# A change to a kernel

A Trainium2 kernel in raw Bass. Each change is traced through the code before it is run; then its result is given, and at the end why.

## The kernel

This version passes the check below. Parts that the changes do not touch are left out, as marked.

~~~python
from contextlib import ExitStack
import concourse.bass as bass
from concourse import mybir
ALU = mybir.AluOpType
ACT = mybir.ActivationFunctionType
AX = mybir.AxisListType
F32 = mybir.dt.float32
I16 = mybir.dt.int16
U16 = mybir.dt.uint16
U32 = mybir.dt.uint32
P = 128
SEQ = 64
D = 128
PAIR = P // SEQ
EPS = 1e-5
EXPERTS = 8
GROUP = 4
GCOLS = GROUP * P
DUO = 2
H0, HD0 = 8, 64
INNER = H0 * HD0
HPAIRS = H0 // 2
VW = HD0 + 1
# ... lines 24 to 32 left out
C_IDENT, C_COS, C_SIN, C_IOTA, C_MASK8, C_CAUSAL, C_MHALF, C_HEAD, C_ONES = \
    0, 128, 192, 256, 264, 272, 336, 340, 342
C_END = C_ONES + 128
class Tile:
    def __init__(self, idx, par):
        self.idx, self.par = idx, par
    def has(self, k):
        return not isinstance(self.idx, int) or self.idx >= k
    def back(self, k):
        return Tile(self.idx - k, (self.par - k) % 2)
class Signal:
    def __init__(self, sem, per=1, base=0):
        self.sem, self.per, self.base = sem, per, base
# ... lines 46 to 52 left out
    def at(self, t):
        return self.sems[t.par]
# ... lines 55 to 57 left out
        for sem in self.sems:
            eng.wait_ge(sem, self.base + n // 2 * 16 * self.per)
def steps(eng, n, lead, lag, body):
    def fixed(s):
        body(lambda k: Tile(s + k, (s + k) % 2) if 0 <= s + k < n else None)
    first = (lag + 3) // 2 * 2
    end = first + (n - lead - first) // 2 * 2
    if end - first < 4:
        for s in range(-lead, n + lag):
            fixed(s)
        return
    for s in range(-lead, first):
        fixed(s)
    with eng.Fori(first // 2, end // 2) as i:
        for u in range(2):
            body(lambda k, u=u: Tile(i * 2 + (u + k), (u + k) % 2))
    for s in range(end, n + lag):
        fixed(s)
class Kit:
    def __init__(self, nc, ctx, args, out):
        self.nc, self.ctx, self.a, self.out = nc, ctx, args, out
        self.T = args["x"].shape[0] // PAIR
        self.psum = ctx.enter_context(nc.psum_tensor("banks", [P, 8, 512], F32))
        self.x = self.sb("x_tiles", [P, self.T, D])
        self.konst = self.sb("konst", [P, C_END])
        self.arena = self.sb("arena", [P, 30720])
        self.taken, self.fronts, self.sems, self.counted = 0, {}, {}, {}
        self.ident = self.konst[:, C_IDENT:C_IDENT + P]
        self.st = self.sb("bn_parts", [P, GROUP, 2, 6])
        self.mv = self.sb("mean_var", [P, GROUP, 2, 2])
        self.ve = self.sb("var_eps", [P, GROUP, 2])
        self.rstd = self.sb("rstd", [P, GROUP, 2])
        self.xh = self.sb("xhat", [P, GROUP, D])
# ... lines 91 to 93 left out
        self.ctxT_dram = nc.dram_tensor("ctxT_scratch", [self.T, P, P], F32, kind="Internal").ap()
# ... lines 95 to 97 left out
    def sb(self, name, shape, dt=F32):
        return self.ctx.enter_context(self.nc.sbuf_tensor(name, shape, dt))
    def sem(self, name):
        return self.ctx.enter_context(self.nc.semaphore(name))
# ... lines 102 to 105 left out
    def sig(self, n, name, per=1):
        sem, base = self.shared_sem(name)
        self.counted[name] = base + per * n
        return Signal(sem, per, base)
    def sigs(self, n, names):
        return {name: self.sig(n, name, per) for name, per in names.items()}
    def transfers(self, n, name, per=1):
        (even, base), (odd, _) = (self.shared_sem(name + side) for side in ("_even", "_odd"))
        for side in ("_even", "_odd"):
            self.counted[name + side] = base + n // 2 * 16 * per
        return Transfers(even, odd, base, per)
    def stage_memory(self):
        self.taken = 0
    def take(self, cols):
        a = self.arena[:, self.taken:self.taken + cols]
        self.taken += cols
        assert self.taken <= 30720, self.taken
        return a
# ... lines 124 to 127 left out
    def hold(self, eng):
        eng.sem_inc(self.gate_pass, 1)
def tile_stats(k, f, dve, t, slot):
    dve.bn_stats(k.st[:, slot, 0, :], k.x[:, t.idx, :]).then_inc(f["stats"].sem, 1)
    dve.wait_ge(*f["stats"](t))
    k.hold(dve)
    dve.bn_aggr(k.mv[:, slot, 0, :], k.st[:, slot, 0, :]).then_inc(f["aggr"].sem, 1)
# ... lines 135 to 138 left out
                       EPS * EPS if twice else EPS, ALU.mult, ALU.add).then_inc(f["vareps"].sem, 1)
    pool.wait_ge(*f["vareps"](t))
    pool.tensor_tensor(k.rstd[:, slot, 0:1], k.ve[:, slot, 0:1], k.konst[:, C_MHALF:C_MHALF + 1],
                       ALU.pow).then_inc(f["rstd_ready"].sem, 1)
def tile_xhat(k, f, dve, t, slot, out=None):
    dve.wait_ge(*f["rstd_ready"](t))
    dve.tensor_scalar(k.xh[:, slot, :] if out is None else out, k.x[:, t.idx, :], k.mv[:, slot, 0, 0:1],
                      k.rstd[:, slot, 0:1], ALU.subtract, ALU.mult).then_inc(f["xhat_ready"].sem, 1)
# ... lines 147 to 153 left out
    nc, a, ps = k.nc, k.a, k.psum
# ... lines 155 to 171 left out
    k.A = [sb("A2", [P, D]), sb("A3", [P, D])]
    k.B = [sb("B2", [P, D]), sb("B3", [P, D])]
    k.bqk, k.bout = sb("bqk", [P, 1]), sb("bout", [P, D])
# ... lines 175 to 229 left out
        for dst, src in loads[0::2]:
# ... lines 231 to 237 left out
        for dst, src in loads[1::2]:
# ... lines 239 to 244 left out
        for dst, src in ((k.wfc1[:, :], ps[:, 0, :]), (k.wpr1[:, :, :].rearrange("p c d -> p (c d)"), ps[:, 1, :]),
                         (woT, ps[:, 2, 0:D]), (k.wg0[:, :], ps[:, 2, 2 * D:2 * D + EXPERTS]),
                         (k.b1c[:, :], ps[:, 2, 3 * D:3 * D + CHUNKS2])):
# ... lines 248 to 262 left out
        for dst, src in ((k.wq0, wq_raw), (k.wk0, wk_raw)):
# ... lines 264 to 269 left out
        dve.tensor_reduce(q_max, q_raw, AX.X, ALU.max, apply_absolute_value=True).then_inc(dequant, 1)
# ... lines 271 to 318 left out
    return dict(sync=sync, scalar=scalar, vector=vector, tensor=tensor)
def attention0(k, no):
    nc, ps, T = k.nc, k.psum, k.T
# ... lines 322 to 324 left out
    two = lambda n: [k.take(n) for _ in range(2)]
# ... lines 326 to 332 left out
    V = [v.rearrange("p (b h e) -> p b h e", b=PAIR, e=VW) for v in two(PAIR * H0 * VW)]
    mx = k.take(PAIR * HPAIRS)
    prob = k.take(PAIR * 512).rearrange("p (b n) -> p b n", b=PAIR)
    probT = k.take(PAIR * 512).rearrange("p (b c n) -> p b c n", b=PAIR, c=HPAIRS)
    rec = k.take(H0)
    on = k.take(INNER)
# ... lines 339 to 344 left out
    preset = k.sem("L0_preset")
    ctx_dram = k.a["ctx_1024"].rearrange("(t b) s d -> t (b s) d", b=PAIR)
# ... lines 347 to 350 left out
        def body(at):
            if t := at(3):
                if t.has(2):
                    sp.wait_ge(*f["xT_psum"](t.back(2)))
                sp.dma_start(cin[t.par], ctx_dram[t.idx]).then_inc(ctx_loaded.at(t), 16)
            if t := at(1):
                sp.wait_ge(*s["z_ready"](t))
                sp.dma_start(k.z1T_dram[t.idx], z1o[t.par]).then_inc(k.z1T_stored.at(t), 16)
                sp.wait_ge(*s["ctxT_sb"](t))
                sp.dma_start(k.ctxT_dram[t.idx], cto[t.par]).then_inc(k.ctxT_stored.at(t), 16)
                sp.wait_ge(*s["kc"](t))
                if t.has(1):
                    sp.wait_ge(*s["ksin"](t.back(1)))
                for to, of in ((slice(0, 64), slice(64, P)), (slice(64, P), slice(0, 64))):
                    sp.dma_start(kr[to, :], kc[of, :]).then_inc(swapped.at(t), 16)
        steps(sp, T, 3, 1, body)
    def gpsimd(pool):
# ... lines 368 to 371 left out
        def body(at):
            if t := at(2):
                sl = t.par
                pool.wait_ge(*f["aggr"](t))
                k.hold(pool)
                pool.tensor_scalar(k.ve[:, sl, 0:1], k.mv[:, sl, 0, 1:2], 1.0 + EPS, EPS * EPS, ALU.mult, ALU.add)
                pool.tensor_scalar(k.ve[:, sl, 1:2], k.mv[:, sl, 1, 1:2], 1.0, EPS, ALU.mult, ALU.add)\
                    .then_inc(f["vareps"].sem, 1)
                pool.wait_ge(*f["vareps"](t))
                pool.tensor_tensor(k.rstd[:, sl, :], k.ve[:, sl, :],
                                   k.konst[:, C_MHALF:C_MHALF + 2], ALU.pow).then_inc(f["rstd_ready"].sem, 1)
# ... lines 383 to 395 left out
                    mm.then_inc(s["s_psum"].sem, 1)
# ... lines 397 to 417 left out
                mm.then_inc(s["q_psum"].sem, 1)
# ... lines 419 to 427 left out
                pe.transpose(ps[:, 4, 2 * P:3 * P], cin[t.par], k.ident).then_inc(f["xT_psum"].sem, 1)
# ... lines 429 to 433 left out
                mm.then_inc(s["out_psum"].sem, 1)
# ... lines 435 to 442 left out
                    mm.then_inc(s["pt_psum"].sem, 1)
# ... lines 444 to 452 left out
                    mm.then_inc(s["v_psum"].sem, 1)
# ... lines 454 to 465 left out
    def vector(dve):
        k.ready(dve)
        def body(at):
            if t := at(2):
                sl = t.par
# ... lines 471 to 473 left out
                dve.bn_stats(k.st[:, sl, 0, :], k.x[:, t.idx, :]).then_inc(f["stats"].sem, 1)
# ... lines 475 to 477 left out
                dve.bn_aggr(k.mv[:, sl, 0, :], k.st[:, sl, 0, :]).then_inc(f["aggr"].sem, 1)
# ... lines 479 to 481 left out
                dve.reciprocal(rec.rearrange("p (k h) -> p k h", k=2), heads[:, :, :, HD0]).then_inc(s["recip"].sem, 1)
# ... lines 483 to 491 left out
                    dve.tensor_reduce(m, sc, AX.X, ALU.max).then_inc(s["smax"].sem, 1)
# ... lines 493 to 495 left out
                        .then_inc(s["sshift"].sem, 1)
            if t := at(2):
                sl = t.par
# ... lines 499 to 507 left out
            if t := at(2):
                sl = t.par
# ... lines 510 to 520 left out
                    .then_inc(f["x_updated"].sem, 1)
# ... lines 522 to 542 left out
                    act.activation(prob[:, b], prob[:, b], ACT.Exp, scale=HD0 ** -0.5).then_inc(s["prob"].sem, 1)
# ... lines 544 to 566 left out
                        .then_inc(s["pt_sb"].sem, 1)
# ... lines 568 to 571 left out
                                   ACT.Copy).then_inc(s["v_sb"].sem, 1)
        steps(act, T, 2, 1, body)
    return dict(sync=sync, gpsimd=gpsimd, tensor=tensor, vector=vector, scalar=scalar)
def sub(g, j):
    return Tile(g.idx * GROUP + j, j % 2)
# ... lines 577 to 601 left out
def group_front(k, f, xTg, bank, twice=False):
    def dve_stats(dve, g, j):
        dve.bn_stats(k.st[:, j, 0, :], k.x[:, sub(g, j).idx, :]).then_inc(f["stats"].sem, 1)
# ... lines 605 to 608 left out
            dve.bn_aggr(k.mv[:, j, 0, :], k.st[:, j, 0, :]).then_inc(f["aggr"].sem, 1)
# ... lines 610 to 619 left out
    dve_part.stats, dve_part.aggr, dve_part.xhat = dve_stats, dve_aggr, dve_xhat
# ... lines 621 to 625 left out
                           EPS * EPS if twice else EPS, ALU.mult, ALU.add).then_inc(f["vareps"].sem, GROUP)
        pool.wait_ge(*f["vareps"](last))
        pool.tensor_tensor(k.rstd[:, :, 0], k.ve[:, :, 0], k.konst[:, C_MHALF:C_MHALF + GROUP],
                           ALU.pow).then_inc(f["rstd_ready"].sem, GROUP)
# ... lines 630 to 635 left out
        mm.then_inc(f["xT_psum"].sem, 1)
    def act_part(act, g):
        act.wait_ge(*f["xT_psum"](g))
        act.activation(xTg[g.par], k.psum[:, bank, :], ACT.Copy).then_inc(f["xT_sb"].sem, 1)
# ... lines 640 to 644 left out
class Combine:
# ... lines 646 to 651 left out
    def scalar(self, act, g, j, coef, bank):
        s, t = self.s, sub(g, j)
        act.wait_ge(*s["y_psum"](t))
        if t.has(2):
            act.wait_ge(*s["summed"](t.back(2), 1))
        for i, e in enumerate(self.experts[1]):
            act.activation(self.scaled[t.par][:, i * D:(i + 1) * D], self.k.psum[:, bank, i * D:(i + 1) * D],
                           ACT.Copy, scale=coef[:, j, e:e + 1]).then_inc(s["scaled"].sem, 1)
# ... lines 660 to 671 left out
    def vector(self, dve, g, j, coef, bank):
        s, t = self.s, sub(g, j)
        x, half = self.k.x[:, t.idx, :], self.half[t.par]
        def add(i, into, base):
# ... lines 676 to 689 left out
        dve.tensor_tensor(x, x, half, ALU.add).then_inc(self.f["x_updated"].sem, 1)
def experts0(k, no):
    ps, G = k.psum, k.T // GROUP
# ... lines 693 to 703 left out
    d_front, p_front, t_front, a_front = group_front(k, f, xTg, 0)
    wide = [P, GROUP, EXPERTS]
    def gpsimd(pool):
        def body(at):
            if g := at(2):
                p_front(pool, g)
            if g := at(0):
                for j in range(GROUP):
                    combine.gpsimd(pool, g, j)
# ... lines 713 to 763 left out
        def body(at):
            if g := at(2):
                for j in range(GROUP):
                    d_front.stats(dve, g, j)
                d_front.aggr(dve, g)
            def tile(j):
                if g := at(0):
                    combine.vector(dve, g, j, coef[g.par], 2 + j)
            if g := at(1):
                top_two(g)
            tile(0)
            if g := at(2):
                for j in range(GROUP):
                    d_front.xhat(dve, g, j)
            tile(1)
            if g := at(1):
                coefficients(g)
            tile(2)
            tile(3)
        steps(dve, G, 2, 0, body)
    def scalar(act):
        def body(at):
            for j in range(GROUP):
                if g := at(0):
                    if j == 0:
                        act.wait_ge(*s["coef"](g))
                    combine.scalar(act, g, j, coef[g.par], 6 + j % 2)
                if j == 0 and (g := at(1)):
                    act.wait_ge(*s["gap"](g))
                    act.activation(e, gap, ACT.Exp).then_inc(s["e"].sem, 1)
            if g := at(2):
                a_front(act, g)
        steps(act, G, 2, 0, body)
    return dict(gpsimd=gpsimd, tensor=tensor, vector=vector, scalar=scalar)
def attention1(k, no):
    ps, T = k.psum, k.T
# ... lines 800 to 802 left out
    two = lambda n: [k.take(n) for _ in range(2)]
    HALF = H1 // 2
# ... lines 805 to 810 left out
    mx = k.take(H1).rearrange("p (n h) -> p n h", n=2)
    prob = [v.rearrange("p (n h i) -> p n h i", n=2, h=HALF) for v in two(H1 * SEQ)]
    probT = k.take(H1 * SEQ).rearrange("p (n i) -> p n i", n=2)
    rec = k.take(H1)
    on, oT = k.take(D), k.take(D)
# ... lines 816 to 819 left out
    preset = k.sem("A1_preset")
    def sync(sp):
        def body(at):
            if t := at(3):
                if t.has(2):
                    sp.wait_ge(*s["vq_psum"](t.back(2)))
                for u in range(2):
                    sp.dma_start(zs[t.par][:, :, u, :], k.z1T_dram[t.idx].rearrange("p (b i) -> p b i", b=PAIR))\
                        .then_inc(loads[u].at(t), 16)
# ... lines 829 to 838 left out
        def body(at):
            if t := at(3):
                tile_rstd(k, f, pool, t, t.par, True)
# ... lines 842 to 850 left out
                        .then_inc(s["s_psum"].sem, 1)
            if t := at(-2):
                pe.wait_ge(*s["ot_sb"](t))
                pe.matmul(ps[:, 0, D:2 * D], oT, k.w1a[:, 3, :], start=True, stop=True).then_inc(s["out_psum"].sem, 1)
# ... lines 855 to 904 left out
    def vector(dve):
# ... lines 906 to 914 left out
        def body(at):
# ... lines 916 to 932 left out
            if t := at(-2):
                dve.wait_ge(*s["out_psum"](t))
                dve.scalar_tensor_tensor(out=k.x[:, t.idx, :], in0=ps[:, 0, D:2 * D], scalar=k.gates[:, 1:2],
                                         in1=k.x[:, t.idx, :], op0=ALU.mult, op1=ALU.add)\
                    .then_inc(f["x_updated"].sem, 1)
            if t := at(-1):
                dve.wait_ge(*s["recip"](t))
                dve.tensor_tensor(on.rearrange("p (n e) -> p n e", e=HD1), heads[:, :, 0:HD1],
                                  rec.unsqueeze(2).broadcast_to([P, H1, HD1]), ALU.mult).then_inc(s["onorm"].sem, 1)
            if t := at(2):
                dve.wait_ge(*s["k_psum"](t))
                dve.tensor_tensor(KM[t.par], ps[:, 2, 0:P].rearrange("p (n i) -> p n i", n=2).unsqueeze(2)
                                  .broadcast_to([P, 2, HALF, SEQ]),
                                  k.konst[:, C_MASK8:C_MASK8 + HALF].unsqueeze(1).unsqueeze(3)
                                  .broadcast_to([P, 2, HALF, SEQ]), ALU.mult).then_inc(s["km"].sem, 1)
# ... lines 948 to 950 left out
    def scalar(act):
        act.wait_ge(preset, 8)
        def body(at):
            if t := at(0):
                for n in range(2):
                    act.wait_ge(*s["sshift"](t, n + 1))
                    act.activation(prob[t.par][:, n], prob[t.par][:, n], ACT.Exp, scale=HD1 ** -0.5)\
                        .then_inc(s["prob"].sem, 1)
            if t := at(1):
                act.wait_ge(*s["vq_psum"](t))
                for b in range(PAIR):
                    rows = slice(64 * b, 64 * b + 64)
                    act.activation(QB[t.par][rows, :, b, :], ps[rows, 1, 0:P].rearrange("p (n i) -> p n i", n=2),
                                   ACT.Copy).then_inc(s["qb"].sem, 1)
                for h in range(2):
                    rows = slice(64 * h, 64 * h + 64)
                    act.activation(VB[t.par][rows, :, :, h, 0:HD1],
                                   ps[rows, 1, D:3 * D].rearrange("p (b n h e) -> p b n h e", b=PAIR, h=2,
                                                                  e=HD1)[:, :, :, h],
                                   ACT.Copy).then_inc(s["vb"].sem, 1)
            if t := at(0):
                for n in range(2):
                    act.wait_ge(*s["pt_psum"](t, n + 1))
                    act.activation(probT[:, n], ps[:, 5 + n, :], ACT.Copy).then_inc(s["pt_sb"].sem, 1)
            if t := at(-1):
                act.wait_ge(*s["ot_psum"](t))
                act.activation(oT, ps[:, 0, 0:D], ACT.Copy).then_inc(s["ot_sb"].sem, 1)
            if t := at(2):
                act.wait_ge(*f["xT_psum"](t))
                act.activation(zt[t.par], ps[:, 1, 3 * D:4 * D], ACT.Identity, scale=k.aff[:, 6:7],
                               bias=k.aff[:, 7:8]).then_inc(s["zt"].sem, 1)
# ... lines 982 to 1001 left out
def spiking1(k, no):
# ... lines 1003 to 1008 left out
    sq = [v.rearrange("p (c n) -> p c n", c=NC) for v in (k.take(NC * GCOLS) for _ in range(2))]
    count = [k.take(GCOLS) for _ in range(2)]
    edges = spike_thresholds()
    s = k.sigs(G, dict(h_psum=NC, relu=NC, sq=NC, y_psum=1, count=SPIKE_STEPS))
    d_front, p_front, t_front, a_front = group_front(k, f, xTg, 0)
    Y = 5
    def gpsimd(pool):
        def body(at):
            if g := at(3):
                p_front(pool, g)
        steps(pool, G, 3, 0, body)
    def tensor(pe):
        def body(at):
            if g := at(2):
                t_front(pe, g)
            if g := at(1):
                pe.wait_ge(*f["xT_sb"](g))
                for c in range(NC):
                    if g.has(1):
                        pe.wait_ge(*s["relu"](g.back(1), c + 1))
                    pe.matmul(ps[:, 1 + c, :], k.wfc1[:, c * P:(c + 1) * P], xTg[g.par], start=True, stop=True)\
                        .then_inc(s["h_psum"].sem, 1)
            if g := at(0):
                if g.has(2):
                    pe.wait_ge(*s["count"](g.back(2)))
                for j in range(GROUP):
                    for c in range(NC):
                        if j == 0:
                            pe.wait_ge(*s["sq"](g, c + 1))
                        mm = pe.matmul(ps[:, Y + g.par, j * P:(j + 1) * P], sq[g.par][:, c, j * P:(j + 1) * P],
                                       k.wpr1[:, c, :], start=c == 0, stop=c == NC - 1)
                mm.then_inc(s["y_psum"].sem, 1)
        steps(pe, G, 2, 0, body)
    def vector(dve):
        def fired(g, n):
            y, c = ps[:, Y + g.par, :], count[g.par]
            if n == 0:
                dve.wait_ge(*s["y_psum"](g))
                if g.has(2):
                    dve.wait_ge(*f["x_updated"](sub(g.back(2), GROUP - 1)))
                dve.tensor_scalar(c, y, edges[0], None, ALU.is_gt).then_inc(s["count"].sem, 1)
            else:
                dve.wait_ge(*s["count"](g, n))
                dve.scalar_tensor_tensor(out=c, in0=y, scalar=edges[n], in1=c, op0=ALU.is_gt, op1=ALU.add)\
                    .then_inc(s["count"].sem, 1)
        def update(g):
            dve.wait_ge(*s["count"](g))
            x = k.x[:, bass.ds(g.idx * GROUP, GROUP), :].rearrange("p j n -> p (j n)")
            dve.scalar_tensor_tensor(out=x, in0=count[g.par], scalar=k.spike_gate[:, :], in1=x, op0=ALU.mult,
                                     op1=ALU.add).then_inc(f["x_updated"].sem, GROUP)
        def body(at):
            g, new = at(-1), at(3)
            for n in range(GROUP):
                if new:
                    d_front.stats(dve, new, n)
                if g:
                    fired(g, n)
            if new:
                d_front.aggr(dve, new)
            if g:
                fired(g, SPIKE_STEPS - 1)
            if new:
                for j in range(GROUP):
                    d_front.xhat(dve, new, j)
            if g:
                update(g)
        steps(dve, G, 3, 1, body)
    def scalar(act):
        def body(at):
            if g := at(2):
                a_front(act, g)
            if g := at(1):
                for c in range(NC):
                    act.wait_ge(*s["h_psum"](g, c + 1))
                    if g.has(1):
                        act.wait_ge(*s["sq"](g.back(1), c + 1))
                    act.activation(relu[:, c, :], ps[:, 1 + c, :], ACT.Relu).then_inc(s["relu"].sem, 1)
                for c in range(NC):
                    act.wait_ge(*s["relu"](g, c + 1))
                    if c == 0 and g.has(2):
                        act.wait_ge(*s["y_psum"](g.back(2)))
# ... lines 1090 to 1282 stand in the diff
    ps, G = k.psum, k.T // GROUP
    f = group_signals(k, no)
    k.stage_memory()
    xTg = [k.take(GCOLS) for _ in range(2)]
    hT = [v.rearrange("p (c n) -> p c n", c=CHUNKS2) for v in (k.take(CHUNKS2 * GCOLS) for _ in range(2))]
    small = lambda: k.take(GROUP * EXPERTS).rearrange("p (j e) -> p j e", j=GROUP)
    score, shifted, expd, hits, coef = small(), small(), small(), small(), [small() for _ in range(2)]
    route = Route(k)
    smax, ssum, srec = k.take(GROUP), k.take(GROUP), k.take(GROUP)
    coefT = k.take(GCOLS)
    b2sum = [k.take(GCOLS) for _ in range(2)]
    combine = Combine(k, f, (range(0, EXPERTS, 2), range(1, EXPERTS, 2)), extra=True)
    y_psum = combine.s["y_psum"]
    s = k.sigs(G, dict(
        l_psum=1, score=1, smax=1, shifted=1, expd=1, ssum=1, srec=1, routing_prob=1, hits=1, coef=1, ct_psum=1,
        ct_sb=1, b2_psum=1, b2_sb=1, h_psum=CHUNKS2, h_sb=CHUNKS2))
    d_front, p_front, t_front, a_front = group_front(k, f, xTg, 0)
    wide = [P, GROUP, EXPERTS]
    def gpsimd(pool):
        def body(at):
            if g := at(2):
                p_front(pool, g)
            if g := at(0):
                pool.wait_ge(*s["b2_sb"](g))
                for j in range(GROUP):
                    combine.gpsimd(pool, g, j, b2sum[g.par])
        steps(pool, G, 2, 0, body)
    def tensor(pe):
# ... lines 1311 to 1318 left out
        def outputs(g, j):
            cols = slice(j * P, (j + 1) * P)
            t = sub(g, j)
            if t.has(2):
                pe.wait_ge(*f["x_updated"](t.back(2)))
            def out(e):
                return ps[:, 4 + t.par + 2 * (e % 2), (e // 2) * D:(e // 2 + 1) * D]
            for pair in range(EXPERTS // 2):
                both = (2 * pair, 2 * pair + 1)
                for e in both:
                    pe.matmul(out(e), hT[g.par][:, e, cols], k.w2a[:, e, :], start=True, stop=False)
                for e in both:
                    rows = slice(64 * (e % 2), 64 * (e % 2) + 64)
                    mm = pe.matmul(out(e), hT[g.par][rows, EXPERTS + pair, cols], k.w2b[rows, pair, :],
                                   start=False, stop=True)
            mm.then_inc(y_psum.sem, 1)
        def body(at):
# ... lines 1336 to 1339 left out
            if nxt:
                pe.wait_ge(*f["xT_sb"](nxt))
# ... lines 1342 to 1354 left out
            if nxt:
                hidden(nxt, 8)
                pe.wait_ge(*s["coef"](nxt))
                for j in range(GROUP):
                    mm = pe.transpose(ps[0:EXPERTS, 1, j * P:(j + 1) * P], coef[nxt.par][:, j], k.ident)
# ... lines 1360 to 1371 left out
    def vector(dve):
        def scores(g):
            dve.wait_ge(*s["l_psum"](g))
            dve.tensor_tensor(score, ps[:, 1, 0:GROUP * EXPERTS].rearrange("p (j e) -> p j e", j=GROUP),
                              k.br2[:, :].unsqueeze(1).broadcast_to(wide), ALU.add).then_inc(s["score"].sem, 1)
            dve.wait_ge(*s["score"](g))
            dve.tensor_reduce(smax, score, AX.X, ALU.max).then_inc(s["smax"].sem, 1)
            dve.wait_ge(*s["smax"](g))
            dve.tensor_tensor(shifted, score, smax.unsqueeze(2).broadcast_to(wide), ALU.subtract)\
                .then_inc(s["shifted"].sem, 1)
        def routing(g):
            dve.wait_ge(*s["expd"](g))
            dve.tensor_reduce(ssum, expd, AX.X, ALU.add).then_inc(s["ssum"].sem, 1)
            dve.wait_ge(*s["ssum"](g))
            dve.reciprocal(srec, ssum).then_inc(s["srec"].sem, 1)
# ... lines 1387 to 1393 left out
            dve.tensor_tensor(hits, route.hit[0], route.hit[1], ALU.add).then_inc(s["hits"].sem, 1)
            dve.wait_ge(*s["hits"](g))
            if g.has(2):
                dve.wait_ge(*f["x_updated"](sub(g.back(2), GROUP - 1)))
            dve.scalar_tensor_tensor(out=coef[g.par], in0=hits, scalar=k.gates[:, 6:7], in1=route.score,
                                     op0=ALU.mult, op1=ALU.mult).then_inc(s["coef"].sem, 1)
        def body(at):
            g, nxt, new = at(0), at(1), at(2)
            if new:
                for j in range(GROUP):
                    d_front.stats(dve, new, j)
                d_front.aggr(dve, new)
            if g:
                combine.vector(dve, g, 0, coef[g.par], 4)
            if nxt:
                scores(nxt)
            if new:
                for j in range(GROUP):
                    d_front.xhat(dve, new, j)
            if g:
                combine.vector(dve, g, 1, coef[g.par], 5)
            if nxt:
                routing(nxt)
            if g:
                combine.vector(dve, g, 2, coef[g.par], 4)
                combine.vector(dve, g, 3, coef[g.par], 5)
# ... lines 1420 to 1450 left out
def quantised3(k, no):
# ... lines 1452 to 1454 left out
    W = CHUNKS3 * GCOLS
# ... lines 1456 to 1462 left out
    gq, sig, sigq = [half(W) for _ in range(2)], [k.take(W) for _ in range(2)], k.take(W // 2).bitcast(U16)
# ... lines 1464 to 1475 left out
    scale = {n: sb(f"scale_{n}", [P, w]) for n, w in dict(x=1, ug=2, gs=1, o=1).items()}
# ... lines 1477 to 1486 left out
    d_front, p_front, _, _ = group_front(k, f, None, 0)
# ... lines 1488 to 1669 left out
    def scalar(act):
        def normalise(at):
            if g := at(1):
                act.wait_ge(*s["shift"](g))
                for j in range(GROUP):
                    act.activation(xhs[:, g.idx, j * P:(j + 1) * P], k.x[:, sub(g, j).idx, :], ACT.Identity,
                                   scale=affine[:, g.par, 0, j:j + 1],
                                   bias=affine[:, g.par, 1, j:j + 1]).then_inc(s["xhs"].sem, 1)
# ... lines 1678 to 1686 left out
        def second(at):
            if g := at(0):
                for c in range(CHUNKS3):
                    act.wait_ge(*s["c_psum"](g, c + 1))
                    k.hold(act)
                    act.activation(upq[:, g.idx, c * GCOLS:(c + 1) * GCOLS], ps[:, 1 + c, :], ACT.Copy,
                                   scale=inv["ug"][:, 0:1]).then_inc(s["upq"].sem, 1)
                if g.has(2):
                    act.wait_ge(*s["gs"](g.back(2)))
                for c in range(CHUNKS3):
                    act.wait_ge(*s["c_psum"](g, CHUNKS3 + c + 1))
                    act.activation(gq[g.par][:, c * GCOLS:(c + 1) * GCOLS], ps[:, 1 + CHUNKS3 + c, :], ACT.Copy,
                                   scale=inv["ug"][:, 1:2]).then_inc(s["gq"].sem, 1)
# ... lines 1700 to 1727 left out
def flamingo(nc, args, out, last=8):
    with ExitStack() as ctx:
# ... lines 1730 to 1744 left out
        def _(sp):
# ... lines 1746 to 1755 left out
        def _(pool):
            run(pool, "gpsimd")
        @block.tensor
        def _(pe):
            run(pe, "tensor")
        @block.vector
        def _(dve):
            run(dve, "vector")
        @block.scalar
        def _(act):
            run(act, "scalar")
def shape_constants():
# ... lines 1768 to 1776 left out
    rows = np.arange(P)
# ... lines 1778 to 1797 left out
~~~

## The check

Each version is built for the chip and then run in the instruction-level simulator with its race detector on. The run must end, and the outputs must be finite and agree with the reference within bounds. A version can fail by a data race, a semaphore race, a deadlock, NaN or inf, wrong values, a read of memory that it has not written, or a refusal by the build. The simulator fills memory that was never written with NaN and refuses most reads of bytes that still belong to an earlier tile.

## Change 1, to the kernel above

~~~diff
--- before.py
+++ after.py
@@ -1090,193 +1090,196 @@
                     act.activation(sq[g.par][:, c, :], relu[:, c, :], ACT.Square).then_inc(s["sq"].sem, 1)
         steps(act, G, 2, 0, body)
     return dict(gpsimd=gpsimd, tensor=tensor, vector=vector, scalar=scalar)
+def unrolled(n, lead, lag, body):
+    for s in range(-lead, n + lag):
+        body(lambda k: Tile(s + k, (s + k) % 2) if 0 <= s + k < n else None)
 def context_attention(layer):
     biased, masked = layer == 2, layer == 3
     SCALE = D ** -0.5
+    LEAD = 5
     def stage(k, no):
-        ps, N = k.psum, k.T // DUO
+        ps, G = k.psum, k.T // GROUP
         f = k.front(no)
-        f["xT_psum"] = k.sig(N, "xT_psum")
+        f.update(k.sigs(G, dict(xT_psum=1, xT_sb=1)))
         k.stage_memory()
         two = lambda n: [k.take(n) for _ in range(2)]
-        by_tile = lambda v: v.rearrange("p (j n) -> p j n", j=DUO)
-        xT, qT = two(DUO * P), two(DUO * P)
-        cT = [by_tile(v) for v in two(DUO * P)]
-        cr = [by_tile(v) for v in two(DUO * D)]
-        pT, uT = two(DUO * P), two(DUO * P)
-        prob, sm = [by_tile(v) for v in two(DUO * P)], [by_tile(v) for v in two(DUO * SEQ)]
-        xb = [by_tile(v) for v in two(DUO * D)]
-        mx, nb, rs, rec = two(DUO), two(DUO), two(DUO), two(DUO)
+        by_tile = lambda v: v.rearrange("p (j n) -> p j n", j=GROUP)
+        xh, xT, qT, pT = two(GCOLS), two(GCOLS), two(GCOLS), two(GCOLS)
+        cT = two(GCOLS)
+        VS = D + 1
+        vb = [by_tile(v) for v in two(GROUP * VS)]
+        prob = [by_tile(v) for v in two(GCOLS)]
+        sm, shifted = by_tile(k.take(GROUP * SEQ)), [by_tile(v) for v in two(GROUP * SEQ)]
+        xb = two(GCOLS)
+        mx, rec = two(GROUP), k.take(GROUP)
         A, B = k.A[layer - 2], k.B[layer - 2]
-        s = k.sigs(N, dict(
-            xT_sb=1, q_psum=1, q_sb=1, s_psum=1, smax=1, nb=1, prob=DUO * PAIR, pt_psum=1, pt_sb=1, u_psum=1,
-            u_sb=1, recip=1, out_psum=1))
+        XT, Q, S, V, PT, OUT = 0, 1, 2, 3, 4, 5
+        HALF = GROUP // 2
+        names = dict(q_psum=1, q_sb=1, s_psum=1, smax=1, sshift=1, prob=PAIR, pt_psum=1, pt_sb=1, v_psum=1, v_sb=1,
+                     recip=2, out_psum=2)
+        names["biased" if biased else "masked"] = 1
+        s = k.sigs(G, names)
         preset = k.sem(f"A{layer}_preset")
-        s["biased" if biased else "masked"] = k.sig(N, "biased" if biased else "masked")
-        cT_loaded, cr_loaded = k.transfers(N, "cT_loaded"), k.transfers(N, "cr_loaded")
-        ctx_dram = k.a["ctx_1024"].rearrange("(n j b) s d -> n (b s) j d", j=DUO, b=PAIR)
-        ctxT_dram = k.ctxT_dram.rearrange("(n j) p i -> n p j i", j=DUO)
-        def tile(d, j):
-            return Tile(d.idx * DUO + j, j)
-        def slots(d):
-            return slice(DUO * d.par, DUO * d.par + DUO)
+        cT_loaded = k.transfers(G, "cT_loaded")
+        ctxT_dram = k.ctxT_dram.rearrange("(n j) p i -> n p j i", j=GROUP)
+        d_front, p_front, _, _ = group_front(k, f, None, XT)
         def sync(sp):
             def body(at):
-                if d := at(2):
-                    if d.has(2):
-                        sp.wait_ge(*s["s_psum"](d.back(2)))
-                    sp.dma_start(cT[d.par], ctxT_dram[d.idx]).then_inc(cT_loaded.at(d), 16)
-                if d := at(1):
-                    if d.has(2):
-                        sp.wait_ge(*s["u_psum"](d.back(2)))
-                    sp.dma_start(cr[d.par], ctx_dram[d.idx]).then_inc(cr_loaded.at(d), 16)
-            steps(sp, N, 2, 0, body)
+                if g := at(4):
+                    if g.has(2):
+                        sp.wait_ge(*s["s_psum"](g.back(2)))
+                        sp.wait_ge(*s["v_psum"](g.back(2)))
+                    sp.dma_start(by_tile(cT[g.par]), ctxT_dram[g.idx]).then_inc(cT_loaded.at(g), 16)
+            unrolled(G, 4, 0, body)
         def gpsimd(pool):
             for n in range(2):
                 pool.memset(prob[n], 0.0).then_inc(preset, 1)
+                pool.memset(vb[n][:, :, D:VS], 1.0).then_inc(preset, 1)
             def body(at):
-                if d := at(4):
-                    pool.wait_ge(*f["aggr"](tile(d, DUO - 1)))
-                    k.hold(pool)
-                    pool.tensor_scalar(k.ve[:, slots(d), 0], k.mv[:, slots(d), 0, 1], 1.0, EPS, ALU.mult, ALU.add)\
-                        .then_inc(f["vareps"].sem, DUO)
-                    pool.wait_ge(*f["vareps"](tile(d, DUO - 1)))
-                    pool.tensor_tensor(k.rstd[:, slots(d), 0], k.ve[:, slots(d), 0],
-                                       k.konst[:, C_MHALF:C_MHALF + DUO], ALU.pow).then_inc(f["rstd_ready"].sem, DUO)
-                if biased and (d := at(0)):
-                    if d.has(2):
-                        pool.wait_ge(*f["x_updated"](tile(d.back(2), DUO - 1)))
+                if g := at(LEAD):
+                    p_front(pool, g)
+                if biased and (g := at(0)):
+                    if g.has(2):
+                        pool.wait_ge(*f["x_updated"](sub(g.back(2), GROUP - 1)))
                         k.hold(pool)
-                    pool.tensor_tensor(xb[d.par], k.x[:, bass.ds(d.idx * DUO, DUO), :],
-                                       k.bout[:, :].unsqueeze(1).broadcast_to([P, DUO, D]), ALU.add)\
+                    pool.tensor_tensor(by_tile(xb[g.par]), k.x[:, g.idx * GROUP:(g.idx + 1) * GROUP, :],
+                                       k.bout[:, :].unsqueeze(1).broadcast_to([P, GROUP, D]), ALU.add)\
                         .then_inc(s["biased"].sem, 1)
-            steps(pool, N, 4, 0, body)
+            unrolled(G, LEAD, 0, body)
         def tensor(pe):
+            pe.wait_ge(preset, 4)
             def body(at):
-                if d := at(-2):
-                    pe.wait_ge(*s["u_sb"](d))
-                    if d.has(2):
-                        pe.wait_ge(*f["x_updated"](tile(d.back(2), DUO - 1)))
-                    for j in range(DUO):
-                        mm = pe.matmul(ps[:, 6 + d.par, j * D:(j + 1) * D], uT[d.par][:, j * P:(j + 1) * P], B[:, :],
+                if g := at(2):
+                    pe.wait_ge(*s["q_sb"](g))
+                    pe.wait_ge(*cT_loaded(g))
+                    if g.has(1):
+                        pe.wait_ge(*s["masked" if masked else "sshift"](g.back(1)))
+                    for j in range(GROUP):
+                        for b in range(PAIR):
+                            cols = slice(j * P + b * SEQ, j * P + (b + 1) * SEQ)
+                            mm = pe.matmul(ps[64 * b:64 * b + 64, S, j * SEQ:(j + 1) * SEQ], qT[g.par][:, cols],
+                                           cT[g.par][:, cols], start=True, stop=True)
+                    mm.then_inc(s["s_psum"].sem, 1)
+                if g := at(3):
+                    pe.wait_ge(*f["xT_sb"](g))
+                    if g.has(1):
+                        pe.wait_ge(*s["q_sb"](g.back(1)))
+                    pe.matmul(ps[:, Q, :], A[:, :], xT[g.par], start=True, stop=True).then_inc(s["q_psum"].sem, 1)
+                if g := at(2):
+                    if g.has(1):
+                        pe.wait_ge(*s["v_sb"](g.back(1)))
+                    for j in range(GROUP):
+                        mm = pe.matmul(ps[:, V, j * D:(j + 1) * D], cT[g.par][:, j * P:(j + 1) * P], B[:, :],
                                        start=True, stop=True)
-                    mm.then_inc(s["out_psum"].sem, 1)
-                if d := at(-1):
-                    pe.wait_ge(*s["pt_sb"](d))
-                    pe.wait_ge(*cr_loaded(d))
-                    if d.has(1):
-                        pe.wait_ge(*s["u_sb"](d.back(1)))
-                    for j in range(DUO):
-                        cols = slice(j * P, (j + 1) * P)
-                        mm = pe.matmul(ps[:, 5, cols], cr[d.par][:, j], pT[d.par][:, cols], start=True, stop=True)
-                    mm.then_inc(s["u_psum"].sem, 1)
-                if d := at(0):
-                    pe.wait_ge(*s["prob"](d))
-                    if d.has(1):
-                        pe.wait_ge(*s["pt_sb"](d.back(1)))
-                    for j in range(DUO):
-                        mm = pe.transpose(ps[:, 4, j * P:(j + 1) * P], prob[d.par][:, j], k.ident)
+                    mm.then_inc(s["v_psum"].sem, 1)
+                if g := at(4):
+                    pe.wait_ge(*f["xhat_ready"](sub(g, GROUP - 1)))
+                    if g.has(1):
+                        pe.wait_ge(*f["xT_sb"](g.back(1)))
+                    for j in range(GROUP):
+                        mm = pe.transpose(ps[:, XT, j * P:(j + 1) * P], xh[g.par][:, j * D:(j + 1) * D], k.ident)
+                    mm.then_inc(f["xT_psum"].sem, 1)
+                if g := at(1):
+                    pe.wait_ge(*s["prob"](g))
+                    if g.has(1):
+                        pe.wait_ge(*s["pt_sb"](g.back(1)))
+                    for j in range(GROUP):
+                        mm = pe.transpose(ps[:, PT, j * P:(j + 1) * P], prob[g.par][:, j], k.ident)
                     mm.then_inc(s["pt_psum"].sem, 1)
-                if d := at(1):
-                    pe.wait_ge(*s["q_sb"](d))
-                    pe.wait_ge(*cT_loaded(d))
-                    if d.has(2):
-                        pe.wait_ge(*s["prob"](d.back(2)))
-                    for j in range(DUO):
-                        for b in range(PAIR):
-                            cols = slice(b * SEQ, (b + 1) * SEQ)
-                            mm = pe.matmul(ps[64 * b:64 * b + 64, 2 + d.par, j * SEQ:(j + 1) * SEQ],
-                                           qT[d.par][:, j * P + b * SEQ:j * P + (b + 1) * SEQ],
-                                           cT[d.par][:, j, cols], start=True, stop=True)
-                    mm.then_inc(s["s_psum"].sem, 1)
-                if d := at(2):
-                    pe.wait_ge(*s["xT_sb"](d))
-                    if d.has(1):
-                        pe.wait_ge(*s["q_sb"](d.back(1)))
-                    pe.matmul(ps[:, 1, 0:DUO * P], A[:, :], xT[d.par], start=True, stop=True)\
-                        .then_inc(s["q_psum"].sem, 1)
-                if d := at(3):
-                    pe.wait_ge(*f["xhat_ready"](tile(d, DUO - 1)))
-                    if d.has(1):
-                        pe.wait_ge(*s["xT_sb"](d.back(1)))
-                    for j in range(DUO):
-                        mm = pe.transpose(ps[:, 0, j * P:(j + 1) * P], k.xh[:, DUO * d.par + j, :], k.ident)
-                    mm.then_inc(f["xT_psum"].sem, 1)
-            steps(pe, N, 3, 2, body)
+                if g := at(0):
+                    pe.wait_ge(*s["pt_sb"](g))
+                    pe.wait_ge(*s["v_sb"](g))
+                    for j in range(GROUP):
+                        if g.has(1) and j % HALF == 0:
+                            pe.wait_ge(*f["x_updated"](sub(g.back(1), j + HALF - 1)))
+                        mm = pe.matmul(ps[:, OUT + j // HALF, j % HALF * VS:(j % HALF + 1) * VS],
+                                       pT[g.par][:, j * P:(j + 1) * P], vb[g.par][:, j], start=True, stop=True)
+                        if j % HALF == HALF - 1:
+                            mm.then_inc(s["out_psum"].sem, 1)
+            unrolled(G, 4, 0, body)
         def vector(dve):
+            def update(g):
+                for h in range(2):
+                    dve.wait_ge(*s["out_psum"](g, h + 1))
+                    sums = ps[:, OUT + h, 0:HALF * VS].rearrange("p (j n) -> p j n", n=VS)[:, :, D]
+                    dve.reciprocal(rec[:, h * HALF:(h + 1) * HALF], sums).then_inc(s["recip"].sem, 1)
+                if biased:
+                    dve.wait_ge(*s["biased"](g))
+                for j in range(GROUP):
+                    if j % HALF == 0:
+                        dve.wait_ge(*s["recip"](g, j // HALF + 1))
+                        k.hold(dve)
+                    x = k.x[:, g.idx * GROUP + j, :]
+                    dve.scalar_tensor_tensor(out=x, in0=ps[:, OUT + j // HALF, j % HALF * VS:j % HALF * VS + D],
+                                             scalar=rec[:, j:j + 1],
+                                             in1=xb[g.par][:, j * D:(j + 1) * D] if biased else x,
+                                             op0=ALU.mult, op1=ALU.add).then_inc(f["x_updated"].sem, 1)
+            def softmax(g):
+                dve.wait_ge(*s["s_psum"](g))
+                src = by_tile(ps[:, S, 0:GROUP * SEQ])
+                if masked:
+                    dve.tensor_tensor(sm, src, k.konst[:, C_CAUSAL:C_CAUSAL + SEQ].unsqueeze(1)
+                                      .broadcast_to([P, GROUP, SEQ]), ALU.mult).then_inc(s["masked"].sem, 1)
+                    dve.wait_ge(*s["masked"](g))
+                    src = sm
+                dve.tensor_reduce(mx[g.par], src, AX.X, ALU.max).then_inc(s["smax"].sem, 1)
+                dve.wait_ge(*s["smax"](g))
+                if g.has(2):
+                    dve.wait_ge(*s["prob"](g.back(2)))
+                dve.tensor_tensor(shifted[g.par], src, mx[g.par].unsqueeze(2).broadcast_to([P, GROUP, SEQ]),
+                                  ALU.subtract).then_inc(s["sshift"].sem, 1)
             def body(at):
-                if d := at(4):
-                    for j in range(DUO):
-                        dve.bn_stats(k.st[:, DUO * d.par + j, 0, :], k.x[:, tile(d, j).idx, :])\
-                            .then_inc(f["stats"].sem, 1)
-                if d := at(-1):
-                    dve.wait_ge(*s["u_psum"](d))
-                    dve.tensor_copy(uT[d.par], ps[:, 5, 0:DUO * P]).then_inc(s["u_sb"].sem, 1)
-                if d := at(4):
-                    dve.wait_ge(*f["stats"](tile(d, DUO - 1)))
-                    k.hold(dve)
-                    for j in range(DUO):
-                        sl = DUO * d.par + j
-                        dve.bn_aggr(k.mv[:, sl, 0, :], k.st[:, sl, 0, :]).then_inc(f["aggr"].sem, 1)
-                if d := at(1):
-                    dve.wait_ge(*s["s_psum"](d))
-                    src = ps[:, 2 + d.par, 0:DUO * SEQ].rearrange("p (j n) -> p j n", j=DUO)
-                    if masked:
-                        dve.tensor_tensor(sm[d.par], src, k.konst[:, C_CAUSAL:C_CAUSAL + SEQ].unsqueeze(1)
-                                          .broadcast_to([P, DUO, SEQ]), ALU.mult).then_inc(s["masked"].sem, 1)
-                        dve.wait_ge(*s["masked"](d))
-                        src = sm[d.par]
-                    dve.tensor_reduce(mx[d.par], src, AX.X, ALU.max).then_inc(s["smax"].sem, 1)
-                if d := at(1):
-                    dve.wait_ge(*s["smax"](d))
-                    dve.tensor_scalar(nb[d.par], mx[d.par], -SCALE, None, ALU.mult).then_inc(s["nb"].sem, 1)
-                if d := at(-2):
-                    dve.wait_ge(*s["out_psum"](d))
+                new, now, old = at(LEAD), at(2), at(-1)
+                if new:
+                    for j in range(GROUP):
+                        d_front.stats(dve, new, j)
+                    d_front.aggr(dve, new)
+                if old:
+                    update(old)
+                if now:
+                    softmax(now)
+                if new:
+                    if new.has(2):
+                        dve.wait_ge(*f["xT_psum"](new.back(2)))
+                    for j in range(GROUP):
+                        tile_xhat(k, f, dve, sub(new, j), j, out=xh[new.par][:, j * D:(j + 1) * D])
+            unrolled(G, LEAD, 1, body)
+        def scalar(act):
+            act.wait_ge(preset, 4)
+            def body(at):
+                if g := at(3):
+                    act.wait_ge(*s["q_psum"](g))
+                    if g.has(2):
+                        act.wait_ge(*s["s_psum"](g.back(2)))
                     if biased:
-                        dve.wait_ge(*s["biased"](d))
-                    for j in range(DUO):
-                        x = k.x[:, tile(d, j).idx, :]
-                        dve.scalar_tensor_tensor(out=x, in0=ps[:, 6 + d.par, j * D:(j + 1) * D],
-                                                 scalar=rec[d.par][:, j:j + 1], in1=xb[d.par][:, j] if biased else x,
-                                                 op0=ALU.mult, op1=ALU.add).then_inc(f["x_updated"].sem, 1)
-                if d := at(4):
-                    if d.has(2):
-                        dve.wait_ge(*f["xT_psum"](d.back(2)))
-                    for j in range(DUO):
-                        tile_xhat(k, f, dve, tile(d, j), DUO * d.par + j)
-                if d := at(0):
-                    dve.wait_ge(*s["prob"](d))
-                    if d.has(2):
-                        dve.wait_ge(*f["x_updated"](tile(d.back(2), DUO - 1)))
-                        k.hold(dve)
-                    dve.reciprocal(rec[d.par], rs[d.par]).then_inc(s["recip"].sem, 1)
-            steps(dve, N, 4, 2, body)
-        def scalar(act):
-            act.wait_ge(preset, 2)
-            def body(at):
-                if d := at(0):
-                    act.wait_ge(*s["pt_psum"](d))
-                    act.activation(pT[d.par], ps[:, 4, 0:DUO * P], ACT.Copy).then_inc(s["pt_sb"].sem, 1)
-                if d := at(1):
-                    act.wait_ge(*s["nb"](d))
-                    for j in range(DUO):
-                        for b in range(PAIR):
-                            rows = slice(64 * b, 64 * b + 64)
-                            src = sm[d.par][rows, j] if masked else ps[rows, 2 + d.par, j * SEQ:(j + 1) * SEQ]
-                            act.activation(prob[d.par][rows, j, b * SEQ:(b + 1) * SEQ], src, ACT.Exp, scale=SCALE,
-                                           bias=nb[d.par][rows, j:j + 1], accum_out=rs[d.par][rows, j:j + 1])\
-                                .then_inc(s["prob"].sem, 1)
-                if d := at(2):
-                    act.wait_ge(*s["q_psum"](d))
-                    if biased:
-                        act.activation(qT[d.par], ps[:, 1, 0:DUO * P], ACT.Identity, bias=k.bqk[:, :])\
+                        act.activation(qT[g.par], ps[:, Q, :], ACT.Identity, bias=k.bqk[:, :])\
                             .then_inc(s["q_sb"].sem, 1)
                     else:
-                        act.activation(qT[d.par], ps[:, 1, 0:DUO * P], ACT.Copy).then_inc(s["q_sb"].sem, 1)
-                if d := at(3):
-                    act.wait_ge(*f["xT_psum"](d))
-                    act.activation(xT[d.par], ps[:, 0, 0:DUO * P], ACT.Copy).then_inc(s["xT_sb"].sem, 1)
-            steps(act, N, 3, 0, body)
+                        act.activation(qT[g.par], ps[:, Q, :], ACT.Copy).then_inc(s["q_sb"].sem, 1)
+                if g := at(2):
+                    act.wait_ge(*s["v_psum"](g))
+                    if g.has(2):
+                        act.wait_ge(*s["out_psum"](g.back(2)))
+                    act.activation(vb[g.par][:, :, 0:D], by_tile(ps[:, V, :]), ACT.Copy).then_inc(s["v_sb"].sem, 1)
+                if g := at(4):
+                    act.wait_ge(*f["xT_psum"](g))
+                    if g.has(2):
+                        act.wait_ge(*s["q_psum"](g.back(2)))
+                    act.activation(xT[g.par], ps[:, XT, :], ACT.Copy).then_inc(f["xT_sb"].sem, 1)
+                if g := at(2):
+                    act.wait_ge(*s["sshift"](g))
+                    if g.has(2):
+                        act.wait_ge(*s["pt_psum"](g.back(2)))
+                    for b in range(PAIR):
+                        rows = slice(64 * b, 64 * b + 64)
+                        act.activation(prob[g.par][rows, :, b * SEQ:(b + 1) * SEQ], shifted[g.par][rows], ACT.Exp,
+                                       scale=SCALE).then_inc(s["prob"].sem, 1)
+                if g := at(1):
+                    act.wait_ge(*s["pt_psum"](g))
+                    if g.has(2):
+                        act.wait_ge(*s["out_psum"](g.back(2)))
+                    act.activation(pT[g.par], ps[:, PT, :], ACT.Copy).then_inc(s["pt_sb"].sem, 1)
+            unrolled(G, 4, 0, body)
         return dict(sync=sync, gpsimd=gpsimd, tensor=tensor, vector=vector, scalar=scalar)
     return stage
 def experts2(k, no):
~~~

### Trace

Step 1. The diff, in order.
- New helper `unrolled`: plain Python steps from -lead to n+lag-1.
- `stage`: the unit changes from a duo to a group of 4. `xT_psum` and `xT_sb` go into `f`. New buffers are `xh`, `vb` (129 columns per tile), `shifted`, single `sm` and single `rec`. `cr`, `uT`, `nb` and `rs` go.
- Banks: XT 0, Q 1, S 2, V 3, PT 4, OUT 5 and 6, all single-buffered.
- Semaphores: `sshift`, `v_psum`, `v_sb`, `recip=2`, `out_psum=2`, `prob=2`; `cr_loaded` goes.
- sync: one load of `cT` per group. gpsimd: four memsets, `p_front`, `xb` per group.
- tensor: order S, Q, V, XT, PT, OUT. vector: `update`, `softmax`, xhat into `xh`. scalar: q, v, xT, exp, pT.

Step 2. Algebra. Before, U = cᵀpᵀ, then Uᵀ·B, divided by the sum from `accum_out`. Now V = `cT`ᵀ·`B` gives [tokens, D], and OUT = `pT`ᵀ·`vb` gives [queries, 129]. Column 128 is the row sum, because `pool.memset(vb[n][:, :, D:VS], 1.0)` fills it and the activation writes only `0:D`. `prob` is zero off the 64x64 diagonal blocks from its memset. The exponent is SCALE·(s−max), the same value as the former bias form. The mask is multiplied in before the max, as before. Does `ctxT_dram` hold the same context as `ctx_1024`? `pe.transpose(..., cin[t.par], k.ident)` transposes the raw context; the copy into `cto` is in left-out lines. The former scores already used it as keys.

Step 3. Space and shapes. Columns: xh, xT, qT, pT 4096; cT 1024; vb 1032; prob 1024; sm 256; shifted 512; xb 1024; small 12. That is 8980 of 30720. An OUT bank holds 2·129 = 258 fp32 of 512; V and XT hold 512. Each `start=True` clears bits in its bank, but every matmul here is a complete group, so nothing accumulates over it. Each VectorE instruction has at most one PSUM input. GpSimd touches SBUF only. All is fp32.

Step 4. Semaphore totals per group: s_psum 1, q 1, v 1, pt 1, prob 2 (b=0,1), recip 2 (h=0,1), out_psum 2 (j=1 and j=3), x_updated 4, xhat_ready 4, vareps and rstd 4 by `p_front`. All agree with the declared counts, so the bases of later stages hold. Each of these semaphores has one incrementing engine. Preset reaches 4 and is awaited as 4 by PE and ACT. `cT_loaded`: load g+2 on the same side waits for `s_psum(g)`, which itself followed the wait for load g, so the two never share an in-flight count.

Step 5. Can the queues block each other? Step s, middle trip:
- PE: S(s+2) needs q_sb(s+2) from ACT step s-1 and sshift(s+1) or masked(s+1) from DVE step s-1. Q(s+3) needs xT_sb(s+3), ACT step s-1. V(s+2) needs v_sb(s+1). XT(s+4) needs xhat(s+4), DVE step s-1. PT(s+1) needs prob(s+1), ACT step s-1. OUT(s) needs pt_sb(s), ACT step s-1, and x_updated(s-1), DVE step s.
- DVE: update(s-1) needs out_psum(s-1), PE step s-1. softmax(s+2) needs S(s+2), PE step s. xhat(s+5) needs rstd(s+5), whose aggr came earlier in the same step.
- ACT: vb(s+2) waits for out_psum(s), the last item of PE step s, which needs only the earlier items above. prob(s+2) needs sshift(s+2).
- Pool: xb(s) waits for x_updated(s-2).

First trip s=-5: only stats, aggr and xhat of group 0 run. Last, s=G: only update(G-1). No cycle appears.

Step 6. PSUM reuse. Q(g) waits for q_sb(g-1), V for v_sb(g-1), XT for xT_sb(g-1), PT for pt_sb(g-1). S(g) waits for sshift(g-1) when biased, after both reads of the bank; when masked, only the masking multiply reads the bank. OUT: at j=0, `x_updated(sub(g.back(1), 1))`, at j=2 tile 3 of g-1. Tiles 0 and 1 are the only users of bank 5, and their reciprocal was awaited before them. No two engines meet in one bank.

Step 7. SBUF reuse across engines. qT waits s_psum(g-2), xT waits q_psum(g-2), vb and pT wait out_psum(g-2) at full count, prob waits pt_psum(g-2), shifted waits prob(g-2), xh waits xT_psum(g-2), and xb waits x_updated(g-2). cT waits both s_psum and v_psum. Each closes by its own line.

Step 8. Reuse within VectorE. `rec[:, 0:2]` is rewritten after out_psum(g,1), which PE gave after x_updated of tile 1 of g-1; the other half likewise. `mx[par]`: s_psum(g) follows PT(g-2), which followed prob(g-2), which followed sshift(g-2). `sm` is now single: does masked(g) overwrite what sshift(g-1) is reading? No VectorE wait names sshift(g-1) on the masked path. Between them VectorE waits on its own later work: the `stats` wait inside aggr, awaiting bn_stats issued after sshift(g-1). In the tail, with `new` None, take g=G-2: update(G-5) waits for `recip`, issued after sshift(G-3). The Trainium skill's PSUM page calls the VectorE queue strict FIFO, so the later completion covers the earlier read. `mv` against xhat of the previous group rests on the same thing.

Step 9. Read after write within VectorE: masked, smax and recip are each awaited before use. tile_xhat waits `rstd_ready` of sub(g,j), whose count moves by 4 at once. `ve` and `rstd` use slot j, the slots `p_front` fills.

Step 10. Stage start: the first cT loads, the memsets and the reads of `ctxT_dram` have no wait in the stage. The code that runs stages is left out; the former stage began the same accesses at the same unguarded point, so that boundary is unseen rather than altered in kind. G is assumed even for `n // 2`; T is not printed.

Step 11. Weighing. No fault was found. The riskiest new access is the single `sm`, closed by the self-waits on `stats` and `recip` in a FIFO queue; a stricter race detector would be the first way to fail. The forecast is a pass.

Verdict before the run: it passes the check (chance of passing: 80 in 100).

### Result

The version passed the check. It also gave the right result on a Trainium2 chip.

## Why change 1 passed

A near version failed with a semaphore race:

~~~text
SemaphoreRace: PE (I-3317) waits for semaphore $181 cT_loaded_even >= 16, which can be met by SP (I-271) (incremented it to 16) and also by SP (I-273) (incremented it to 32): on hardware the wait may pass after either.
~~~

From that version to this one:

~~~diff
--- before.py
+++ after.py
@@ -1106,5 +1106,5 @@
         by_tile = lambda v: v.rearrange("p (j n) -> p j n", j=GROUP)
         xh, xT, qT, pT = two(GCOLS), two(GCOLS), two(GCOLS), two(GCOLS)
-        cT = [k.take(GCOLS) for _ in range(4)]
+        cT = two(GCOLS)
         VS = D + 1
         vb = [by_tile(v) for v in two(GROUP * VS)]
@@ -1127,8 +1127,8 @@
             def body(at):
                 if g := at(4):
-                    if g.has(4):
-                        sp.wait_ge(*s["s_psum"](g.back(4)))
-                        sp.wait_ge(*s["v_psum"](g.back(4)))
-                    sp.dma_start(by_tile(cT[g.idx % 4]), ctxT_dram[g.idx]).then_inc(cT_loaded.at(g), 16)
+                    if g.has(2):
+                        sp.wait_ge(*s["s_psum"](g.back(2)))
+                        sp.wait_ge(*s["v_psum"](g.back(2)))
+                    sp.dma_start(by_tile(cT[g.par]), ctxT_dram[g.idx]).then_inc(cT_loaded.at(g), 16)
             unrolled(G, 4, 0, body)
         def gpsimd(pool):
@@ -1159,5 +1159,5 @@
                             cols = slice(j * P + b * SEQ, j * P + (b + 1) * SEQ)
                             mm = pe.matmul(ps[64 * b:64 * b + 64, S, j * SEQ:(j + 1) * SEQ], qT[g.par][:, cols],
-                                           cT[g.idx % 4][:, cols], start=True, stop=True)
+                                           cT[g.par][:, cols], start=True, stop=True)
                     mm.then_inc(s["s_psum"].sem, 1)
                 if g := at(3):
@@ -1170,5 +1170,5 @@
                         pe.wait_ge(*s["v_sb"](g.back(1)))
                     for j in range(GROUP):
-                        mm = pe.matmul(ps[:, V, j * D:(j + 1) * D], cT[g.idx % 4][:, j * P:(j + 1) * P], B[:, :],
+                        mm = pe.matmul(ps[:, V, j * D:(j + 1) * D], cT[g.par][:, j * P:(j + 1) * P], B[:, :],
                                        start=True, stop=True)
                     mm.then_inc(s["v_psum"].sem, 1)
~~~

The place most easily broken is the `cT` load semaphore. `cT_loaded` has only two semaphores, chosen by `self.sems[t.par]`, so groups g and g+2 raise the same one by 16. The version keeps two buffers, and the load of group g first waits for `s["s_psum"](g.back(2))` and `s["v_psum"](g.back(2))`. PE issues that score matmul only after `pe.wait_ge(*cT_loaded(g))` for g-2, so load g-2 has landed and its wait has passed before load g is issued.

The near version had four buffers and waited on `g.back(4)`. Loads 0 and 2 could then both be in flight on the even semaphore. The message shows this: PE waits for `cT_loaded_even >= 16`, which SP (I-271) can meet by reaching 16 and SP (I-273) by reaching 32. These are likely the loads of groups 0 and 2; the message does not name the groups.

The rule is in the message and in the skill's DMA page: two DMAs in flight on one semaphore can fill each other's count before either has fully landed, so where a wait counts only one of them, each in-flight slot needs its own semaphore. Only the buffer count, its index and the wait distance differ between the versions.

The trace in hindsight. The forecast was right. Step 4 decided it: load g+2 on one side waits for `s_psum(g)`, which followed the wait for load g, "so the two never share an in-flight count". The near version's message confirms exactly that point. Step 11 ranked the single `sm` as riskiest; the run settles that doubt for the race detector, and the load semaphore was the riskier place. Step 8's closing of `sm` by later self-waits in the FIFO queue is borne out.

Step 4's preset count and semaphore totals recount correctly, as do the 8980 columns of step 3. One sentence of step 5 is too narrow: on the first trip, s=-5, it is not only stats, aggr and xhat of group 0 that run, since gpsimd is also `unrolled(G, LEAD, 0, body)` and runs `p_front` of group 0, on which that xhat waits; the conclusion of the step stands. Steps 2 and 10 rested on left-out lines (the copy into `cto`, the stage runner, T); the pass settles both for these inputs.

To carry over. When a change alters the number of DMA buffers, compare it with the number of semaphores the loads rotate over: the wait before each load must ensure that the previous load on the same semaphore has landed, unless no wait counts the one without the other.
